# A change to a kernel

A Trainium2 kernel in Tile for eight cores. Each change is traced through the code before it is run; then its result is given, and at the end why.

## The inputs

From the reference program:

~~~python
kernel_name = 'mk_flamingo_gated_d2_seqx_r8_370c61'
~~~

The reference program's inputs, by name, type and shape, before any split over the cores:

~~~text
x: bfloat16 [64, 64, 128]
ctx_1024: bfloat16 [64, 64, 128]
g_xattn: bfloat16 [2]
g_ffn: bfloat16 [2]
L0_xattn_wq_w: bfloat16 [128, 128]
L0_xattn_wq_b: bfloat16 [128]
L0_xattn_wk_w: bfloat16 [128, 128]
L0_xattn_wk_b: bfloat16 [128]
L0_xattn_wv_w: bfloat16 [128, 128]
L0_xattn_wv_b: bfloat16 [128]
L0_xattn_wo_w: bfloat16 [128, 128]
L0_xattn_wo_b: bfloat16 [128]
L0_ffn_Wg: bfloat16 [128, 8]
L0_ffn_W1: bfloat16 [8, 128, 256]
L0_ffn_W2: bfloat16 [8, 128, 256]
L0_ffn_W3: bfloat16 [8, 256, 128]
L1_xattn_w_sim: bfloat16 [384]
L1_xattn_b_sim: bfloat16 [1]
L1_xattn_W_qv: bfloat16 [512, 128]
L1_xattn_b_qv: bfloat16 [128]
L1_ffn_Wg: bfloat16 [8, 128]
L1_ffn_bg: bfloat16 [8]
L1_ffn_W1: bfloat16 [8, 64, 128]
L1_ffn_W2: bfloat16 [8, 128, 64]
~~~

## The kernel

This version passes the check below.

~~~python
import numpy as np
import concourse.tile as tile
from concourse import bass, mybir
BF = mybir.dt.bfloat16
F16 = mybir.dt.float16
F32 = mybir.dt.float32
AF = mybir.ActivationFunctionType
OP = mybir.AluOpType
AX = mybir.AxisListType
PIECES = [(0, 1), (2, 3)]
def input_shard_spec():
    s = (("core_a", "core_b", "hbm"), None, None)
    return {"x": s, "ctx_1024": s}
def _head_masks():
    d = np.arange(128)
    return np.stack([((d % 32) // 8 == j) for j in range(4)], 1).astype(np.float32)
def kernel(tc: tile.TileContext, ins: dict, outs: list) -> None:
    nc = tc.nc
    out = outs[0]
    mask_d = nc.inline_tensor(_head_masks(), name="mask_d")
    with (
        tc.sbuf_pool(name="w", bufs=1) as W,
        tc.sbuf_pool(name="work", bufs=2) as K,
        tc.psum_pool(name="ps", bufs=2) as PS,
    ):
        def wt(shape, dt, name):
            return W.tile(shape, dt, name=name)
        def kt(shape, dt, name, bufs=2):
            return K.tile(shape, dt, name=name, tag=name, bufs=bufs)
        NB = {"S": 3, "t": 2, "m": 2, "y": 1}
        def bank(tag, shape, dt=F32):
            return PS.tile(list(shape), dt, name="ps_" + tag, tag=tag, bufs=NB[tag])
        x_sb = wt([128, 4, 128], BF, "x_sb")
        c_sb = wt([128, 4, 128], BF, "c_sb")
        w4 = [wt([128, 128], BF, "w4_%d" % i) for i in range(4)]
        msk = wt([128, 4], F32, "msk")
        bcol = wt([128, 4], BF, "bcol")
        rows = wt([11, 128], BF, "rows")
        gts = wt([128, 4], BF, "gts")
        bgb = wt([128, 8], BF, "bgb")
        W1 = wt([128, 8, 256], BF, "W1")
        W2 = wt([128, 8, 256], BF, "W2")
        W3 = wt([128, 8, 2, 128], BF, "W3")
        Wg0 = wt([128, 8], BF, "Wg0")
        Wqv = wt([128, 4, 128], BF, "Wqv")
        V1 = wt([128, 4, 128], BF, "V1")
        V2 = wt([128, 8, 64], BF, "V2")
        bqv = wt([128, 128], BF, "bqv")
        xv = ins["x"][:, :, :].rearrange("b t d -> (b t) d").rearrange("(i p) d -> p i d", p=128)
        cv = ins["ctx_1024"][:, :, :].rearrange("b t d -> (b t) d").rearrange("(i p) d -> p i d", p=128)
        L0 = "L0_xattn_"
        nc.sync.dma_start(out=x_sb[:], in_=xv)
        nc.scalar.dma_start(out=w4[0][:], in_=ins[L0 + "wk_w"][:, :])
        nc.sync.dma_start(out=c_sb[:], in_=cv)
        nc.scalar.dma_start(out=w4[2][:], in_=ins[L0 + "wq_w"][:, :])
        with nc.allow_non_contiguous_dma("bias columns"):
            for i, k in enumerate(["wq_b", "wk_b", "wv_b", "wo_b"]):
                eng = nc.sync if i < 2 else nc.scalar
                eng.dma_start(out=bcol[:, i:i + 1], in_=ins[L0 + k][:].unsqueeze(1), allow_slow_non_contiguous=True)
        nc.sync.dma_start(out=msk[:], in_=mask_d[:, :])
        nc.scalar.dma_start(out=w4[1][:], in_=ins[L0 + "wv_w"][:, :])
        nc.scalar.dma_start(out=w4[3][:], in_=ins[L0 + "wo_w"][:, :])
        nc.sync.dma_start(out=gts[:, 0:2], in_=ins["g_xattn"][:].unsqueeze(0).to_broadcast([128, 2]))
        nc.sync.dma_start(out=gts[:, 2:4], in_=ins["g_ffn"][:].unsqueeze(0).to_broadcast([128, 2]))
        nc.sync.dma_start(out=Wg0[:], in_=ins["L0_ffn_Wg"][:, :])
        for q in range(2):
            e = slice(4 * q, 4 * q + 4)
            nc.sync.dma_start(out=W1[:, e, :], in_=ins["L0_ffn_W1"][e].rearrange("e c h -> c e h"))
            nc.sync.dma_start(out=W2[:, e, :], in_=ins["L0_ffn_W2"][e].rearrange("e c h -> c e h"))
            nc.sync.dma_start(out=W3[:, e].rearrange("p e k c -> p (e k) c"),
                              in_=ins["L0_ffn_W3"][e].rearrange("e (k p) c -> p (e k) c", p=128))
        nc.sync.dma_start(out=V1[:], in_=ins["L1_ffn_W1"][:, :, :].rearrange("e r d -> (e r) d").rearrange("(k p) d -> p k d", p=128))
        nc.sync.dma_start(out=V2[:], in_=ins["L1_ffn_W2"][:, :, :].rearrange("e d r -> d e r"))
        nc.sync.dma_start(out=rows[0:3, :], in_=ins["L1_xattn_w_sim"][:].rearrange("(a d) -> a d", d=128))
        nc.sync.dma_start(out=rows[3:11, :], in_=ins["L1_ffn_Wg"][:, :])
        nc.sync.dma_start(out=bqv[:], in_=ins["L1_xattn_b_qv"][:].unsqueeze(0).to_broadcast([128, 128]))
        nc.sync.dma_start(out=bgb[:], in_=ins["L1_ffn_bg"][:].unsqueeze(0).to_broadcast([128, 8]))
        nc.sync.dma_start(out=Wqv[:], in_=ins["L1_xattn_W_qv"][:, :].rearrange("(k p) c -> p k c", p=128))
        def identity(dt, name):
            t = wt([128, 128], dt, name)
            nc.gpsimd.memset(t[:], 0.0)
            nc.gpsimd.affine_select(out=t[:], in_=t[:], compare_op=OP.not_equal, fill=1.0, base=0,
                                    pattern=[[-1, 128]], channel_multiplier=1)
            return t
        idb = identity(BF, "idb")
        idh = identity(F16, "idh")
        mhalf = wt([128, 2], F32, "mhalf")
        nc.gpsimd.memset(mhalf[:], -0.5)
        Vbd = wt([128, 4, 16, 2, 9], BF, "Vbd")
        nc.gpsimd.memset(Vbd[:], 0.0)
        nc.gpsimd.memset(Vbd[0:64, :, :, 0, 8:9], 1.0)
        nc.gpsimd.memset(Vbd[64:128, :, :, 1, 8:9], 1.0)
        idf = identity(F32, "idf")
        onesh = wt([128, 128], F16, "onesh")
        nc.gpsimd.memset(onesh[:], 1.0)
        Abd = wt([128, 4, 128], F16, "Abd")
        nc.gpsimd.memset(Abd[:], 0.0)
        Bbd = wt([128, 4, 2], F16, "Bbd")
        nc.gpsimd.memset(Bbd[:], 0.0)
        tg = wt([128, 4], F32, "tg")
        nc.scalar.activation(tg[:], gts[:], AF.Tanh)
        bc = wt([128, 4], F32, "bc")
        nc.vector.tensor_copy(bc[:], bcol[:])
        wT = [wt([128, 128], BF, "wT_%d" % i) for i in range(4)]
        def wtrans(i, ev):
            p = bank("t", (128, 128), BF)
            nc.tensor.transpose(p[:], w4[i][:], idb[:])
            ev(wT[i][:], p[:])
        cT = wt([128, 512], BF, "cT")
        KT = wt([128, 512], F16, "KT")
        def prep_k():
            wtrans(0, nc.scalar.copy)
            p = bank("t", (128, 512), BF)
            for i in range(4):
                nc.tensor.transpose(p[:, i * 128:(i + 1) * 128], c_sb[:, i, :], idb[:])
            nc.scalar.copy(cT[:], p[:])
            wtrans(2, nc.scalar.copy)
            p = bank("m", (128, 512))
            nc.tensor.matmul(p[:], wT[0][:], cT[:], start=True, stop=True)
            nc.scalar.activation(KT[:], p[:], AF.Identity, bias=bc[:, 1:2])
        def prep_v():
            wtrans(1, nc.scalar.copy)
            wtrans(3, nc.scalar.copy)
            p = bank("m", (128, 4, 16, 8))
            for i in range(4):
                nc.tensor.matmul(p[:, i].rearrange("p h d -> p (h d)"), cT[:, i * 128:(i + 1) * 128], wT[1][:], start=True, stop=True)
            for i in range(4):
                for b in range(2):
                    s = slice(64 * b, 64 * b + 64)
                    nc.scalar.copy(Vbd[s, i, :, b, 0:8], p[s, i])
        xr = wt([128, 4, 128], F32, "xr")
        def prep_xr():
            p = bank("m", (128, 128))
            nc.tensor.matmul(p[:], bcol[:, 2:3].to_broadcast([128, 128]), wT[3][:], start=True, stop=False)
            nc.tensor.matmul(p[:], bcol[:, 3:4].to_broadcast([128, 128]), idb[:], start=False, stop=True)
            t = kt([128, 128], F32, "t_b")
            nc.scalar.activation(t[:], p[:], AF.Copy, scale=tg[:, 0:1])
            for i in range(4):
                nc.gpsimd.tensor_tensor(xr[:, i, :], t[:], x_sb[:, i, :], OP.add)
        def layernorm(src, name, nt):
            st = kt([128, nt, 6], F32, "ln_st")
            mv = kt([128, nt, 2], F32, "ln_mv")
            for i in range(nt):
                nc.vector.bn_stats(st[:, i, :], src[i])
                nc.vector.bn_aggr(mv[:, i, :], st[:, i, :])
            ve = kt([128, nt], F32, "ln_ve")
            nc.vector.tensor_scalar(ve[:], mv[:, :, 1], 1e-5, None, OP.add)
            rs = kt([128, nt], F32, "ln_rs")
            nc.gpsimd.tensor_tensor(rs[:], ve[:], mhalf[:, 0:nt], OP.pow)
            y = kt([128, nt, 128], F16, name)
            for i in range(nt):
                nc.vector.tensor_scalar(y[:, i, :], src[i], mv[:, i, 0:1], rs[:, i:i + 1], OP.subtract, OP.mult)
            return y
        def transposed(y, name, nt, ev):
            p = bank("t", (128, nt * 128), F16)
            for i in range(nt):
                nc.tensor.transpose(p[:, i * 128:(i + 1) * 128], y[:, i, :], idh[:])
            r = kt([128, nt * 128], F16, name)
            ev(r[:], p[:])
            return r, p
        def route(lg, nt):
            t8 = kt([128, nt, 8], F32, "rt_t8")
            for i in range(nt):
                nc.vector.max(t8[:, i, :], lg[:, i, :])
            d = kt([128, nt], F32, "rt_d")
            nc.vector.tensor_tensor(d[:], t8[:, :, 0], t8[:, :, 1], OP.subtract)
            th = kt([128, nt], F32, "rt_th")
            nc.scalar.activation(th[:], d[:], AF.Tanh, scale=0.5)
            a = kt([128, nt, 8], F32, "rt_a")
            b = kt([128, nt, 8], F32, "rt_b")
            sh = [128, nt, 8]
            nc.vector.tensor_tensor(a[:], lg[:], t8[:, :, 1:2].to_broadcast(sh), OP.is_ge)
            nc.vector.tensor_tensor(b[:], lg[:], t8[:, :, 0:1].to_broadcast(sh), OP.is_ge)
            nc.vector.tensor_scalar(a[:], a[:], 0.5, None, OP.mult)
            nc.vector.tensor_tensor(b[:], b[:], a[:], OP.subtract)
            nc.vector.tensor_tensor(b[:], b[:], th[:].unsqueeze(2).to_broadcast(sh), OP.mult)
            C = kt([128, nt, 8], F16, "rt_C")
            nc.vector.tensor_tensor(C[:], a[:], b[:], OP.add)
            return C
        x1 = wt([128, 4, 128], F32, "x1")
        def attn_q(ts):
            nt = len(ts)
            n = nt * 128
            xn = layernorm([x_sb[:, t, :] for t in ts], "xn", nt)
            xT, _ = transposed(xn, "xT", nt, nc.vector.tensor_copy)
            p = bank("m", (128, n))
            nc.tensor.matmul(p[:], wT[2][:], xT[:], start=True, stop=True)
            Q = kt([128, n], F16, "Q")
            nc.scalar.activation(Q[:], p[:], AF.Identity, bias=bc[:, 0:1])
            Qm = kt([128, 4, n], F16, "Qm")
            for j in range(4):
                nc.vector.tensor_scalar(Qm[:, j, :], Q[:], msk[:, j:j + 1], None, OP.mult)
            return Qm
        def attn_s(ts, Qm):
            nt = len(ts)
            Ps = []
            for g in range(4):
                S = bank("S", (128, nt, 256))
                r = slice(32 * g, 32 * g + 32)
                for i, t in enumerate(ts):
                    for b in range(2):
                        nc.tensor.matmul(
                            S[64 * b:64 * b + 64, i, :],
                            KT[r, t * 128 + b * 64:t * 128 + b * 64 + 64],
                            Qm[r, :, i * 128 + b * 64:i * 128 + b * 64 + 64],
                            start=True, stop=True)
                P = kt([128, nt, 256], BF, "P", bufs=8)
                nc.scalar.activation(P[:], S[:], AF.Exp, scale=float(1 / np.sqrt(8.0)))
                Ps.append(P)
            return Ps
        def attn_o(ts, Ps):
            nt = len(ts)
            at = kt([64, 2 * nt, 128], F16, "at")
            for i, t in enumerate(ts):
                O = bank("m", (64, 16, 2, 9))
                for h in range(16):
                    nc.tensor.matmul(O[:, h].rearrange("p b n -> p (b n)"),
                                     Ps[h // 4][:, i, 64 * (h % 4):64 * (h % 4) + 64],
                                     Vbd[:, t, h].rearrange("p b n -> p (b n)"),
                                     start=True, stop=True)
                rs = kt([64, 16, 2], F32, "rs")
                nc.vector.reciprocal(rs[:], O[:, :, :, 8])
                nc.vector.tensor_tensor(
                    at[:, 2 * i:2 * i + 2, :].rearrange("p b (h d) -> p h b d", d=8),
                    O[:, :, :, 0:8], rs[:].unsqueeze(3).to_broadcast([64, 16, 2, 8]), OP.mult)
            p = bank("t", (128, nt * 128), F16)
            for b in range(2 * nt):
                nc.tensor.transpose(p[:, 64 * b:64 * b + 64], at[:, b, :], idh[0:64, 0:64])
            aT = kt([128, nt * 128], F16, "aT")
            nc.scalar.copy(aT[:], p[:])
            p = bank("m", (128, nt, 128))
            for i in range(nt):
                nc.tensor.matmul(p[:, i], aT[:, i * 128:(i + 1) * 128], wT[3][:], start=True, stop=True)
            s = slice(ts[0], ts[0] + nt)
            nc.vector.scalar_tensor_tensor(x1[:, s, :], p[:], tg[:, 0:1], xr[:, s, :], OP.mult, OP.add)
        def ffn0_pre(ts):
            nt = len(ts)
            y = layernorm([x1[:, t, :] for t in ts], "hn", nt)
            hT, _ = transposed(y, "hT", nt, nc.vector.tensor_copy)
            p = bank("m", (128, nt, 8))
            for i in range(nt):
                nc.tensor.matmul(p[:, i], hT[:, i * 128:(i + 1) * 128], Wg0[:], start=True, stop=True)
            lg = kt([128, nt, 8], F32, "lg")
            nc.vector.tensor_copy(lg[:], p[:])
            return hT, route(lg, nt)
        x2 = wt([128, 4, 128], F32, "x2")
        def ffn0(ts, hT, C):
            nt = len(ts)
            n = nt * 128
            eu = 2 // nt
            xc = kt([128, 8, n], F16, "xc")
            cs = kt([128, 8, n], F16, "cs")
            ne = 4 // nt
            for e0 in range(0, 8, ne):
                cb = bank("t", (128, ne, n))
                for k in range(ne):
                    for i in range(nt):
                        nc.tensor.matmul(cb[:, k, i * 128:(i + 1) * 128],
                                         C[:, i, e0 + k:e0 + k + 1].to_broadcast([128, 128]), idh[:],
                                         start=True, stop=True)
                nc.scalar.copy(cs[:, e0:e0 + ne], cb[:])
                for k in range(ne):
                    nc.gpsimd.tensor_tensor(xc[:, e0 + k], hT[:], cs[:, e0 + k], OP.mult)
            y = bank("y", (128, nt, 128))
            for e0 in range(0, 8, eu):
                h = bank("S", (128, eu, 2, n))
                for f in range(eu):
                    for k in range(2):
                        nc.tensor.matmul(h[:, f, k], W1[:, e0 + f, k * 128:(k + 1) * 128], hT[:], start=True, stop=True)
                s = kt([128, eu, 2, n], BF, "s", bufs=4)
                nc.scalar.activation(s[:], h[:], AF.Silu)
                g = bank("S", (128, eu, 2, n))
                for f in range(eu):
                    for k in range(2):
                        nc.tensor.matmul(g[:, f, k], W2[:, e0 + f, k * 128:(k + 1) * 128], xc[:, e0 + f, :], start=True, stop=True)
                m = kt([128, eu, 2, n], BF, "mm", bufs=3)
                nc.vector.tensor_tensor(m[:], s[:], g[:], OP.mult)
                for f in range(eu):
                    e = e0 + f
                    for i in range(nt):
                        for k in range(2):
                            nc.tensor.matmul(y[:, i], m[:, f, k, i * 128:(i + 1) * 128], W3[:, e, k, :],
                                             start=(e == 0 and i == 0 and k == 0), stop=(e == 7 and k == 1),
                                             skip_group_check=True)
            for i, t in enumerate(ts):
                nc.vector.scalar_tensor_tensor(x2[:, t, :], y[:, i], tg[:, 2:3], x1[:, t, :], OP.mult, OP.add)
        V1T = wt([128, 4, 128], BF, "V1T")
        V2T = wt([128, 4, 128], BF, "V2T")
        rcol = wt([128, 11], F32, "rcol")
        rcolb = wt([128, 11], BF, "rcolb")
        tbq = wt([128, 128], F32, "tbq")
        tg2 = wt([128, 1], F32, "tg2")
        bgf = wt([128, 8], F32, "bgf")
        def late_weights():
            p = bank("t", (128, 4, 128), BF)
            for i in range(4):
                nc.tensor.transpose(p[:, i, :], V1[:, i, :], idb[:])
            nc.scalar.copy(V1T[:], p[:])
            p = bank("t", (128, 4, 128), BF)
            for i in range(4):
                nc.tensor.transpose(p[:, i, :], V2[:, 2 * i:2 * i + 2, :].rearrange("p e r -> p (e r)"), idb[:])
            nc.scalar.copy(V2T[:], p[:])
            p = bank("t", (128, 11), BF)
            nc.tensor.transpose(p[:], rows[:], idb[0:11, 0:11])
            nc.scalar.copy(rcol[:], p[:])
            nc.gpsimd.tensor_copy(rcolb[:], rcol[:])
            nc.gpsimd.tensor_scalar(tbq[:], bqv[:], tg[:, 1:2], 1.0, OP.mult, OP.mult)
            nc.gpsimd.tensor_scalar(tg2[:], tg[:, 3:4], 2.0, 1.0, OP.mult, OP.mult)
            nc.gpsimd.tensor_copy(bgf[:], bgb[:])
        x3 = wt([128, 4, 128], F32, "x3")
        def bidaf(ts):
            nt = len(ts)
            n = nt * 128
            xb = kt([128, nt, 128], F32, "xb")
            for i, t in enumerate(ts):
                nc.gpsimd.tensor_tensor(xb[:, i], x2[:, t, :], tbq[:], OP.add)
            en = layernorm([x2[:, t, :] for t in ts], "en", nt)
            eT, pT = transposed(en, "eT", nt, nc.vector.tensor_copy)
            ew = kt([128, n], F16, "ew")
            nc.scalar.activation(ew[:], pT[:], AF.Identity, scale=rcol[:, 2:3], bias=rcol[:, 1:2])
            S = bank("m", (128, nt, 80))
            for i, t in enumerate(ts):
                for b in range(2):
                    col = i * 128 + b * 64
                    nc.tensor.matmul(S[64 * b:64 * b + 64, i, 0:64], ew[:, col:col + 64],
                                     cT[:, t * 128 + b * 64:t * 128 + b * 64 + 64], start=True, stop=True)
                nc.tensor.matmul(S[:, i, 64:65], eT[:, i * 128:(i + 1) * 128], rcolb[:, 0:1], start=True, stop=True)
            nm = kt([128, nt], F32, "nm")
            nc.vector.tensor_reduce(nm[:], S[:, :, 0:64], AX.X, OP.max, negate=True)
            rm = kt([128, nt], F32, "rm")
            nc.vector.tensor_tensor(rm[:], S[:, :, 64], nm[:], OP.subtract)
            sm = kt([128, nt], F32, "sm")
            for i, t in enumerate(ts):
                for b in range(2):
                    s = slice(64 * b, 64 * b + 64)
                    nc.scalar.activation(Abd[s, t, 64 * b:64 * b + 64], S[s, i, 0:64], AF.Exp,
                                         bias=nm[s, i:i + 1], accum_out=sm[s, i:i + 1])
            rc = kt([128, nt], F32, "rc")
            nc.vector.reciprocal(rc[:], sm[:])
            dg = kt([128, nt, 128], F16, "dg")
            p = bank("t", (128, n))
            for i, t in enumerate(ts):
                nc.vector.tensor_scalar(dg[:, i], idh[:], rc[:, i:i + 1], None, OP.mult)
                nc.tensor.matmul(p[:, i * 128:(i + 1) * 128], Abd[:, t], dg[:, i], start=True, stop=True)
            AT = kt([128, n], F16, "AT")
            nc.scalar.copy(AT[:], p[:])
            p = bank("m", (128, n))
            for i, t in enumerate(ts):
                nc.tensor.matmul(p[:, i * 128:(i + 1) * 128], c_sb[:, t, :], AT[:, i * 128:(i + 1) * 128], start=True, stop=True)
            hq = kt([128, n], F16, "hq")
            nc.scalar.copy(hq[:], p[:])
            F2 = kt([128, n], F16, "F2")
            nc.vector.tensor_tensor(F2[:], eT[:], hq[:], OP.mult)
            p = bank("t", (nt, 2, 64))
            nc.tensor.transpose(p[:].rearrange("p b i -> p (b i)"), rm[:], idf[:])
            m2 = kt([nt, 2], F32, "m2")
            nc.vector.reduce_max(m2[:], p[:], AX.X)
            rb = kt([nt, 2, 64], F32, "rb")
            nc.vector.tensor_tensor(rb[:], p[:], m2[:].unsqueeze(2).to_broadcast([nt, 2, 64]), OP.subtract)
            nc.scalar.activation(rb[:], rb[:], AF.Exp)
            p = bank("t", (128, nt))
            nc.tensor.transpose(p[:], rb[:].rearrange("p b i -> p (b i)"), idf[0:nt, 0:nt])
            for b in range(2):
                s = slice(64 * b, 64 * b + 64)
                nc.vector.tensor_copy(Bbd[s, ts[0]:ts[0] + nt, b], p[s, :])
            p = bank("t", (128, 2, nt, 2))
            for i, t in enumerate(ts):
                nc.tensor.matmul(p[:, 0, i], en[:, i, :], Bbd[:, t, :], start=True, stop=True)
                nc.tensor.matmul(p[:, 1, i], onesh[:], Bbd[:, t, :], start=True, stop=True)
            rsum = kt([128, nt, 2], F32, "rsum")
            nc.vector.reciprocal(rsum[:], p[:, 1])
            hc = kt([128, nt, 2], F16, "hc")
            nc.vector.tensor_tensor(hc[:], p[:, 0], rsum[:], OP.mult)
            F3 = kt([128, n], F16, "F3")
            nc.vector.tensor_tensor(F3[:].rearrange("p (b i) -> p b i", i=64), eT[:].rearrange("p (b i) -> p b i", i=64),
                                    hc[:].rearrange("p i b -> p (i b)").unsqueeze(2).to_broadcast([128, 2 * nt, 64]), OP.mult)
            z = bank("m", (128, nt, 128))
            for i in range(nt):
                for k, f in enumerate([eT, hq, F2, F3]):
                    nc.tensor.matmul(z[:, i], f[:, i * 128:(i + 1) * 128], Wqv[:, k, :], start=(k == 0), stop=(k == 3))
            for i, t in enumerate(ts):
                nc.vector.scalar_tensor_tensor(x3[:, t, :], z[:, i], tg[:, 1:2], xb[:, i], OP.mult, OP.add)
        xo = wt([128, 4, 128], BF, "xo")
        def ffn1(ts):
            nt = len(ts)
            n = nt * 128
            nb = 4 // nt
            y = layernorm([x3[:, t, :] for t in ts], "hn4", nt)
            hT, _ = transposed(y, "hT4", nt, nc.vector.tensor_copy)
            p = bank("m", (128, nt, 8))
            for i in range(nt):
                nc.tensor.matmul(p[:, i], hT[:, i * 128:(i + 1) * 128], rcolb[:, 3:11], start=True, stop=True)
            lg = kt([128, nt, 8], F32, "lg")
            nc.vector.tensor_tensor(lg[:], p[:], bgf[:].unsqueeze(1).to_broadcast([128, nt, 8]), OP.add)
            ge = []
            for q in range(0, 4, nb):
                h = bank("S", (128, nb, n))
                for k in range(nb):
                    nc.tensor.matmul(h[:, k], V1T[:, q + k, :], hT[:], start=True, stop=True)
                g = kt([128, nb, n], BF, "ge", bufs=4)
                nc.scalar.activation(g[:], h[:], AF.Gelu)
                ge.append(g)
            C = route(lg, nt)
            yp = bank("y", (128, nt, 128))
            for q in range(0, 4, nb):
                gb = bank("S", (128, nb, n))
                for k in range(nb):
                    e = 2 * (q + k)
                    for i in range(nt):
                        for f in range(2):
                            nc.tensor.matmul(gb[64 * f:64 * f + 64, k, i * 128:(i + 1) * 128],
                                             C[:, i, e + f:e + f + 1].to_broadcast([128, 64]), idh[:],
                                             start=True, stop=True)
                hg = kt([128, nb, n], BF, "hgm")
                nc.vector.tensor_tensor(hg[:], ge[q // nb][:], gb[:], OP.mult)
                for i in range(nt):
                    for k in range(nb):
                        nc.tensor.matmul(yp[:, i], hg[:, k, i * 128:(i + 1) * 128], V2T[:, q + k, :],
                                         start=(q == 0 and i == 0 and k == 0), stop=(q + k == 3),
                                         skip_group_check=True)
            for i, t in enumerate(ts):
                nc.vector.scalar_tensor_tensor(xo[:, t, :], yp[:, i], tg2[:], x3[:, t, :], OP.mult, OP.add)
        prep_k()
        Qs = [attn_q(ts) for ts in PIECES]
        prep_v()
        prep_xr()
        Pp = [attn_s(ts, q) for ts, q in zip(PIECES, Qs)]
        for ts, p in zip(PIECES, Pp):
            attn_o(ts, p)
        late_weights()
        pre = [ffn0_pre(ts) for ts in PIECES]
        for ts, a in zip(PIECES, pre):
            ffn0(ts, *a)
        for ts in PIECES:
            bidaf(ts)
        every = [wt([128, 8, len(ts) * 128], BF, "every%d" % i) for i, ts in enumerate(PIECES)]
        ov = out[:, :, :].rearrange("b t d -> (b t) d").rearrange("(r i p) d -> p r i d", p=128, i=4)
        with tc.collective(replica_groups=[list(range(8))], shared_outs=[e[:] for e in every], sems=len(PIECES)) as cc:
            for k, ts in enumerate(PIECES):
                ffn1(ts)
                nt = len(ts)
                inc = cc.remote_dma_broadcast_einops(
                    every[k][:], xo[:, ts[0]:ts[0] + nt, :].rearrange("p i d -> p (i d)"),
                    remote_sem=cc.sems[k], repeat="R p f -> S p R f")
                cc.wait_inc(cc.sems[k], inc, acquire=[every[k][:]])
                for i, t in enumerate(ts):
                    nc.sync.dma_start(out=ov[:, :, t], in_=every[k][:, :, i * 128:(i + 1) * 128])
~~~

## The check

Each version is built for the chip and then run in the instruction-level simulator with its race detector on. The run must end, and the outputs must be finite and agree with the reference within bounds. A version can fail by a data race, a semaphore race, a deadlock, NaN or inf, wrong values, a read of memory that it has not written, or a refusal by the build. The simulator fills memory that was never written with NaN and refuses most reads of bytes that still belong to an earlier tile. Tile gives a tile its slot at its first write; tiles of one tag take their slots in the order in which the code first writes them, while other ready work may be reordered; a deadlock over slots is found when the kernel is built. The race detector takes semaphore waits and drains, with what follows from them, as order. Queue order serves between TensorE's matmuls and transposes, except in the row-tile case below; on another engine it does not order a compute instruction's write after an earlier compute instruction's read, whatever the distance. It also counts as data races, when nothing orders them, two engines on one PSUM bank and 32-partition quadrant, reads included; two matmuls from different row tiles of one tiling mode into one bank and quadrant; and two Pool instructions in which different Q7 cores both read or both write the same 16 partitions, the cores being counted from each operand's start partition. A wait on an engine's compute instruction covers its earlier compute instructions. Most reads of SBUF or PSUM bytes last written under another tensor's name are refused, padding included.

## Change 1, to the kernel above

~~~diff
--- before.py
+++ after.py
@@ -13,7 +13,8 @@
     return {"x": s, "ctx_1024": s}
 def _head_masks():
     d = np.arange(128)
-    return np.stack([((d % 32) // 8 == j) for j in range(4)], 1).astype(np.float32)
+    return np.concatenate([np.stack([((d % 32) // 8 == j) for j in range(4)], 1),
+                           np.stack([(d // 8 == h) for h in range(16)], 1)], 1).astype(np.float32)
 def kernel(tc: tile.TileContext, ins: dict, outs: list) -> None:
     nc = tc.nc
     out = outs[0]
@@ -33,8 +34,8 @@
         x_sb = wt([128, 4, 128], BF, "x_sb")
         c_sb = wt([128, 4, 128], BF, "c_sb")
         w4 = [wt([128, 128], BF, "w4_%d" % i) for i in range(4)]
-        msk = wt([128, 4], F32, "msk")
-        bcol = wt([128, 4], BF, "bcol")
+        msk = wt([128, 20], F32, "msk")
+        brow = wt([4, 128], BF, "brow")
         rows = wt([11, 128], BF, "rows")
         gts = wt([128, 4], BF, "gts")
         bgb = wt([128, 8], BF, "bgb")
@@ -49,20 +50,41 @@
         xv = ins["x"][:, :, :].rearrange("b t d -> (b t) d").rearrange("(i p) d -> p i d", p=128)
         cv = ins["ctx_1024"][:, :, :].rearrange("b t d -> (b t) d").rearrange("(i p) d -> p i d", p=128)
         L0 = "L0_xattn_"
+        def identity(dt, name):
+            t = wt([128, 128], dt, name)
+            nc.gpsimd.memset(t[:], 0.0)
+            nc.gpsimd.affine_select(out=t[:], in_=t[:], compare_op=OP.not_equal, fill=1.0, base=0,
+                                    pattern=[[-1, 128]], channel_multiplier=1)
+            return t
+        idp = wt([128, 64], F16, "idp")
+        warm = wt([128, 512], BF, "warm")
+        nc.vector.memset(warm[:], 0.0)
+        wact = wt([128, 1], F32, "wact")
+        nc.scalar.activation(wact[:], warm[:, 0:1], AF.Exp)
         nc.sync.dma_start(out=x_sb[:], in_=xv)
         nc.scalar.dma_start(out=w4[0][:], in_=ins[L0 + "wk_w"][:, :])
         nc.sync.dma_start(out=c_sb[:], in_=cv)
         nc.scalar.dma_start(out=w4[2][:], in_=ins[L0 + "wq_w"][:, :])
-        with nc.allow_non_contiguous_dma("bias columns"):
-            for i, k in enumerate(["wq_b", "wk_b", "wv_b", "wo_b"]):
-                eng = nc.sync if i < 2 else nc.scalar
-                eng.dma_start(out=bcol[:, i:i + 1], in_=ins[L0 + k][:].unsqueeze(1), allow_slow_non_contiguous=True)
         nc.sync.dma_start(out=msk[:], in_=mask_d[:, :])
+        idb = identity(BF, "idb")
+        for i, k in enumerate(["wk_b", "wq_b", "wv_b", "wo_b"]):
+            (nc.gpsimd if i < 2 else nc.sync).dma_start(out=brow[i:i + 1, :], in_=ins[L0 + k][:].unsqueeze(0))
+        idh = identity(F16, "idh")
+        mhalf = wt([128, 2], F32, "mhalf")
+        nc.gpsimd.memset(mhalf[:], -0.5)
+        Vbd = wt([128, 4, 16, 2, 9], BF, "Vbd")
+        nc.vector.memset(Vbd[:], 0.0)
+        nc.vector.memset(Vbd[0:64, :, :, 0, 8:9], 1.0)
+        nc.vector.memset(Vbd[64:128, :, :, 1, 8:9], 1.0)
+        onesh = wt([128, 128], F16, "onesh")
+        nc.vector.memset(onesh[:], 1.0)
+        Bbd = wt([128, 4, 2], F16, "Bbd")
+        nc.vector.memset(Bbd[:], 0.0)
         nc.scalar.dma_start(out=w4[1][:], in_=ins[L0 + "wv_w"][:, :])
         nc.scalar.dma_start(out=w4[3][:], in_=ins[L0 + "wo_w"][:, :])
+        nc.sync.dma_start(out=Wg0[:], in_=ins["L0_ffn_Wg"][:, :])
         nc.sync.dma_start(out=gts[:, 0:2], in_=ins["g_xattn"][:].unsqueeze(0).to_broadcast([128, 2]))
         nc.sync.dma_start(out=gts[:, 2:4], in_=ins["g_ffn"][:].unsqueeze(0).to_broadcast([128, 2]))
-        nc.sync.dma_start(out=Wg0[:], in_=ins["L0_ffn_Wg"][:, :])
         for q in range(2):
             e = slice(4 * q, 4 * q + 4)
             nc.sync.dma_start(out=W1[:, e, :], in_=ins["L0_ffn_W1"][e].rearrange("e c h -> c e h"))
@@ -76,31 +98,16 @@
         nc.sync.dma_start(out=bqv[:], in_=ins["L1_xattn_b_qv"][:].unsqueeze(0).to_broadcast([128, 128]))
         nc.sync.dma_start(out=bgb[:], in_=ins["L1_ffn_bg"][:].unsqueeze(0).to_broadcast([128, 8]))
         nc.sync.dma_start(out=Wqv[:], in_=ins["L1_xattn_W_qv"][:, :].rearrange("(k p) c -> p k c", p=128))
-        def identity(dt, name):
-            t = wt([128, 128], dt, name)
-            nc.gpsimd.memset(t[:], 0.0)
-            nc.gpsimd.affine_select(out=t[:], in_=t[:], compare_op=OP.not_equal, fill=1.0, base=0,
-                                    pattern=[[-1, 128]], channel_multiplier=1)
-            return t
-        idb = identity(BF, "idb")
-        idh = identity(F16, "idh")
-        mhalf = wt([128, 2], F32, "mhalf")
-        nc.gpsimd.memset(mhalf[:], -0.5)
-        Vbd = wt([128, 4, 16, 2, 9], BF, "Vbd")
-        nc.gpsimd.memset(Vbd[:], 0.0)
-        nc.gpsimd.memset(Vbd[0:64, :, :, 0, 8:9], 1.0)
-        nc.gpsimd.memset(Vbd[64:128, :, :, 1, 8:9], 1.0)
         idf = identity(F32, "idf")
-        onesh = wt([128, 128], F16, "onesh")
-        nc.gpsimd.memset(onesh[:], 1.0)
-        Abd = wt([128, 4, 128], F16, "Abd")
-        nc.gpsimd.memset(Abd[:], 0.0)
-        Bbd = wt([128, 4, 2], F16, "Bbd")
-        nc.gpsimd.memset(Bbd[:], 0.0)
+        for b in range(2):
+            s = slice(64 * b, 64 * b + 64)
+            nc.gpsimd.tensor_copy(idp[s, :], idh[s, s])
+        wp = bank("t", (128, 512))
+        for i in range(8):
+            nc.tensor.matmul(wp[:], warm[:, 0:128], warm[:], start=True, stop=True)
         tg = wt([128, 4], F32, "tg")
-        nc.scalar.activation(tg[:], gts[:], AF.Tanh)
         bc = wt([128, 4], F32, "bc")
-        nc.vector.tensor_copy(bc[:], bcol[:])
+        bcb = wt([128, 4], BF, "bcb")
         wT = [wt([128, 128], BF, "wT_%d" % i) for i in range(4)]
         def wtrans(i, ev):
             p = bank("t", (128, 128), BF)
@@ -110,29 +117,33 @@
         KT = wt([128, 512], F16, "KT")
         def prep_k():
             wtrans(0, nc.scalar.copy)
+            wtrans(2, nc.scalar.copy)
             p = bank("t", (128, 512), BF)
             for i in range(4):
                 nc.tensor.transpose(p[:, i * 128:(i + 1) * 128], c_sb[:, i, :], idb[:])
             nc.scalar.copy(cT[:], p[:])
-            wtrans(2, nc.scalar.copy)
+            p = bank("t", (128, 4), BF)
+            nc.tensor.transpose(p[:], brow[:], idb[0:4, 0:4])
+            nc.vector.tensor_copy(bc[:], p[:])
+            nc.gpsimd.tensor_copy(bcb[:], bc[:])
             p = bank("m", (128, 512))
             nc.tensor.matmul(p[:], wT[0][:], cT[:], start=True, stop=True)
-            nc.scalar.activation(KT[:], p[:], AF.Identity, bias=bc[:, 1:2])
+            nc.scalar.activation(KT[:], p[:], AF.Identity, bias=bc[:, 0:1])
         def prep_v():
-            wtrans(1, nc.scalar.copy)
-            wtrans(3, nc.scalar.copy)
+            wtrans(1, nc.vector.tensor_copy)
+            wtrans(3, nc.vector.tensor_copy)
             p = bank("m", (128, 4, 16, 8))
             for i in range(4):
                 nc.tensor.matmul(p[:, i].rearrange("p h d -> p (h d)"), cT[:, i * 128:(i + 1) * 128], wT[1][:], start=True, stop=True)
-            for i in range(4):
-                for b in range(2):
-                    s = slice(64 * b, 64 * b + 64)
-                    nc.scalar.copy(Vbd[s, i, :, b, 0:8], p[s, i])
+            for b in range(2):
+                s = slice(64 * b, 64 * b + 64)
+                nc.vector.tensor_copy(Vbd[s, :, :, b, 0:8], p[s])
         xr = wt([128, 4, 128], F32, "xr")
         def prep_xr():
+            nc.scalar.activation(tg[:], gts[:], AF.Tanh)
             p = bank("m", (128, 128))
-            nc.tensor.matmul(p[:], bcol[:, 2:3].to_broadcast([128, 128]), wT[3][:], start=True, stop=False)
-            nc.tensor.matmul(p[:], bcol[:, 3:4].to_broadcast([128, 128]), idb[:], start=False, stop=True)
+            nc.tensor.matmul(p[:], bcb[:, 2:3].to_broadcast([128, 128]), wT[3][:], start=True, stop=False)
+            nc.tensor.matmul(p[:], bcb[:, 3:4].to_broadcast([128, 128]), idb[:], start=False, stop=True)
             t = kt([128, 128], F32, "t_b")
             nc.scalar.activation(t[:], p[:], AF.Copy, scale=tg[:, 0:1])
             for i in range(4):
@@ -162,20 +173,18 @@
             t8 = kt([128, nt, 8], F32, "rt_t8")
             for i in range(nt):
                 nc.vector.max(t8[:, i, :], lg[:, i, :])
+            a = kt([128, nt, 8], F32, "rt_a")
+            c = kt([128, nt, 8], F32, "rt_c")
+            sh = [128, nt, 8]
             d = kt([128, nt], F32, "rt_d")
-            nc.vector.tensor_tensor(d[:], t8[:, :, 0], t8[:, :, 1], OP.subtract)
-            th = kt([128, nt], F32, "rt_th")
-            nc.scalar.activation(th[:], d[:], AF.Tanh, scale=0.5)
-            a = kt([128, nt, 8], F32, "rt_a")
-            b = kt([128, nt, 8], F32, "rt_b")
-            sh = [128, nt, 8]
-            nc.vector.tensor_tensor(a[:], lg[:], t8[:, :, 1:2].to_broadcast(sh), OP.is_ge)
-            nc.vector.tensor_tensor(b[:], lg[:], t8[:, :, 0:1].to_broadcast(sh), OP.is_ge)
-            nc.vector.tensor_scalar(a[:], a[:], 0.5, None, OP.mult)
-            nc.vector.tensor_tensor(b[:], b[:], a[:], OP.subtract)
-            nc.vector.tensor_tensor(b[:], b[:], th[:].unsqueeze(2).to_broadcast(sh), OP.mult)
+            nc.vector.tensor_tensor(d[:], t8[:, :, 0], t8[:, :, 1], OP.add)
+            for i in range(nt):
+                nc.vector.tensor_scalar(a[:, i, :], lg[:, i, :], t8[:, i, 1:2], 0.5, OP.is_ge, OP.mult)
+            nc.vector.scalar_tensor_tensor(c[:], d[:].unsqueeze(2).to_broadcast(sh), -0.5, lg[:], OP.mult, OP.add)
+            th = kt([128, nt, 8], F32, "rt_th")
+            nc.scalar.activation(th[:], c[:], AF.Tanh)
             C = kt([128, nt, 8], F16, "rt_C")
-            nc.vector.tensor_tensor(C[:], a[:], b[:], OP.add)
+            nc.vector.scalar_tensor_tensor(C[:], th[:], 1.0, a[:], OP.add, OP.mult)
             return C
         x1 = wt([128, 4, 128], F32, "x1")
         def attn_q(ts):
@@ -186,7 +195,7 @@
             p = bank("m", (128, n))
             nc.tensor.matmul(p[:], wT[2][:], xT[:], start=True, stop=True)
             Q = kt([128, n], F16, "Q")
-            nc.scalar.activation(Q[:], p[:], AF.Identity, bias=bc[:, 0:1])
+            nc.scalar.activation(Q[:], p[:], AF.Identity, bias=bc[:, 1:2])
             Qm = kt([128, 4, n], F16, "Qm")
             for j in range(4):
                 nc.vector.tensor_scalar(Qm[:, j, :], Q[:], msk[:, j:j + 1], None, OP.mult)
@@ -242,39 +251,42 @@
                 nc.tensor.matmul(p[:, i], hT[:, i * 128:(i + 1) * 128], Wg0[:], start=True, stop=True)
             lg = kt([128, nt, 8], F32, "lg")
             nc.vector.tensor_copy(lg[:], p[:])
-            return hT, route(lg, nt)
+            return y, hT, route(lg, nt)
         x2 = wt([128, 4, 128], F32, "x2")
-        def ffn0(ts, hT, C):
+        def ffn0(ts, hn, hT, C):
             nt = len(ts)
             n = nt * 128
+            ne = 4 // nt
             eu = 2 // nt
-            xc = kt([128, 8, n], F16, "xc")
-            cs = kt([128, 8, n], F16, "cs")
-            ne = 4 // nt
-            for e0 in range(0, 8, ne):
-                cb = bank("t", (128, ne, n))
-                for k in range(ne):
-                    for i in range(nt):
-                        nc.tensor.matmul(cb[:, k, i * 128:(i + 1) * 128],
-                                         C[:, i, e0 + k:e0 + k + 1].to_broadcast([128, 128]), idh[:],
-                                         start=True, stop=True)
-                nc.scalar.copy(cs[:, e0:e0 + ne], cb[:])
-                for k in range(ne):
-                    nc.gpsimd.tensor_tensor(xc[:, e0 + k], hT[:], cs[:, e0 + k], OP.mult)
-            y = bank("y", (128, nt, 128))
+            ss = []
             for e0 in range(0, 8, eu):
                 h = bank("S", (128, eu, 2, n))
                 for f in range(eu):
                     for k in range(2):
                         nc.tensor.matmul(h[:, f, k], W1[:, e0 + f, k * 128:(k + 1) * 128], hT[:], start=True, stop=True)
-                s = kt([128, eu, 2, n], BF, "s", bufs=4)
+                s = kt([128, eu, 2, n], BF, "s", bufs=16)
                 nc.scalar.activation(s[:], h[:], AF.Silu)
-                g = bank("S", (128, eu, 2, n))
+                ss.append(s)
+            dgc = kt([128, nt, 8, 128], F16, "dgc")
+            xc = kt([128, 8, n], F16, "xc")
+            for e0 in range(0, 8, ne):
+                for i in range(nt):
+                    nc.gpsimd.tensor_tensor(dgc[:, i, e0:e0 + ne], idh[:].unsqueeze(1).to_broadcast([128, ne, 128]),
+                                            C[:, i, e0:e0 + ne].unsqueeze(2).to_broadcast([128, ne, 128]), OP.mult)
+                cb = bank("t", (128, ne, n))
+                for i in range(nt):
+                    for k in range(ne):
+                        nc.tensor.matmul(cb[:, k, i * 128:(i + 1) * 128], hn[:, i, :], dgc[:, i, e0 + k],
+                                         start=True, stop=True)
+                nc.scalar.copy(xc[:, e0:e0 + ne], cb[:])
+            y = bank("y", (128, nt, 128))
+            for e0 in range(0, 8, eu):
+                g = bank("m", (128, eu, 2, n))
                 for f in range(eu):
                     for k in range(2):
                         nc.tensor.matmul(g[:, f, k], W2[:, e0 + f, k * 128:(k + 1) * 128], xc[:, e0 + f, :], start=True, stop=True)
                 m = kt([128, eu, 2, n], BF, "mm", bufs=3)
-                nc.vector.tensor_tensor(m[:], s[:], g[:], OP.mult)
+                nc.vector.tensor_tensor(m[:], ss[e0 // eu][:], g[:], OP.mult)
                 for f in range(eu):
                     e = e0 + f
                     for i in range(nt):
@@ -330,23 +342,25 @@
             rm = kt([128, nt], F32, "rm")
             nc.vector.tensor_tensor(rm[:], S[:, :, 64], nm[:], OP.subtract)
             sm = kt([128, nt], F32, "sm")
-            for i, t in enumerate(ts):
+            ea = kt([128, nt, 64], F16, "ea")
+            for i, t in enumerate(ts):
+                nc.scalar.activation(ea[:, i], S[:, i, 0:64], AF.Exp, bias=nm[:, i:i + 1], accum_out=sm[:, i:i + 1])
+            rc = kt([128, nt], F32, "rc")
+            nc.vector.reciprocal(rc[:], sm[:])
+            dg = kt([128, nt, 64], F16, "dg")
+            p = bank("t", (128, nt, 64))
+            for i, t in enumerate(ts):
+                nc.vector.tensor_scalar(dg[:, i], idp[:], rc[:, i:i + 1], None, OP.mult)
                 for b in range(2):
                     s = slice(64 * b, 64 * b + 64)
-                    nc.scalar.activation(Abd[s, t, 64 * b:64 * b + 64], S[s, i, 0:64], AF.Exp,
-                                         bias=nm[s, i:i + 1], accum_out=sm[s, i:i + 1])
-            rc = kt([128, nt], F32, "rc")
-            nc.vector.reciprocal(rc[:], sm[:])
-            dg = kt([128, nt, 128], F16, "dg")
-            p = bank("t", (128, n))
-            for i, t in enumerate(ts):
-                nc.vector.tensor_scalar(dg[:, i], idh[:], rc[:, i:i + 1], None, OP.mult)
-                nc.tensor.matmul(p[:, i * 128:(i + 1) * 128], Abd[:, t], dg[:, i], start=True, stop=True)
-            AT = kt([128, n], F16, "AT")
-            nc.scalar.copy(AT[:], p[:])
+                    nc.tensor.matmul(p[s, i], ea[s, i], dg[s, i], start=True, stop=True)
+            AT = kt([128, nt, 64], F16, "AT")
+            nc.vector.tensor_copy(AT[:], p[:])
             p = bank("m", (128, n))
             for i, t in enumerate(ts):
-                nc.tensor.matmul(p[:, i * 128:(i + 1) * 128], c_sb[:, t, :], AT[:, i * 128:(i + 1) * 128], start=True, stop=True)
+                for b in range(2):
+                    s = slice(64 * b, 64 * b + 64)
+                    nc.tensor.matmul(p[:, i * 128 + 64 * b:i * 128 + 64 * b + 64], c_sb[s, t, :], AT[s, i], start=True, stop=True)
             hq = kt([128, n], F16, "hq")
             nc.scalar.copy(hq[:], p[:])
             F2 = kt([128, n], F16, "F2")
@@ -420,24 +434,30 @@
                                          skip_group_check=True)
             for i, t in enumerate(ts):
                 nc.vector.scalar_tensor_tensor(xo[:, t, :], yp[:, i], tg2[:], x3[:, t, :], OP.mult, OP.add)
+        A, B = PIECES
+        qa = attn_q(A)
         prep_k()
-        Qs = [attn_q(ts) for ts in PIECES]
+        pa = attn_s(A, qa)
+        qb = attn_q(B)
         prep_v()
         prep_xr()
-        Pp = [attn_s(ts, q) for ts, q in zip(PIECES, Qs)]
-        for ts, p in zip(PIECES, Pp):
-            attn_o(ts, p)
+        attn_o(A, pa)
+        pb = attn_s(B, qb)
+        fa = ffn0_pre(A)
+        attn_o(B, pb)
         late_weights()
-        pre = [ffn0_pre(ts) for ts in PIECES]
-        for ts, a in zip(PIECES, pre):
-            ffn0(ts, *a)
-        for ts in PIECES:
-            bidaf(ts)
+        ffn0(A, *fa)
+        fb = ffn0_pre(B)
+        ffn0(B, *fb)
+        bidaf(A)
+        ffn1(A)
+        bidaf(B)
         every = [wt([128, 8, len(ts) * 128], BF, "every%d" % i) for i, ts in enumerate(PIECES)]
         ov = out[:, :, :].rearrange("b t d -> (b t) d").rearrange("(r i p) d -> p r i d", p=128, i=4)
         with tc.collective(replica_groups=[list(range(8))], shared_outs=[e[:] for e in every], sems=len(PIECES)) as cc:
             for k, ts in enumerate(PIECES):
-                ffn1(ts)
+                if k:
+                    ffn1(ts)
                 nt = len(ts)
                 inc = cc.remote_dma_broadcast_einops(
                     every[k][:], xo[:, ts[0]:ts[0] + nt, :].rearrange("p i d -> p (i d)"),
~~~

### Trace

1. The diff, hunk by hunk.
 - `_head_masks` goes from 4 to 20 columns, and `msk` becomes `[128, 20]`.
 - `bcol` is replaced by `brow` `[4, 128]`, filled by four row DMAs in the order wk, wq, wv, wo.
 - `identity` moves up. `idp`, `warm`, `wact` are new, `Abd` goes, and the `Vbd`, `onesh`, `Bbd` memsets move to Vector.
 - A warm-up: eight matmuls into `wp`, tag "t".
 - `prep_k`: `wtrans(2)` moves earlier; a `brow` transpose writes `bc` and `bcb`. KT's bias becomes `bc[:, 0:1]`.
 - `prep_v`: evacuations on Vector, and two `Vbd` copies instead of eight.
 - `prep_xr`: the Tanh into `tg` moves in; `bcb` replaces `bcol`.
 - `route`: a new formula. `attn_q`: bias `bc[:, 1:2]`.
 - `ffn0`: all Silu first, "s" with 16 bufs, new `dgc`, and `g` moves to tag "m".
 - `bidaf`: `ea`, `dg`, `AT` are 64 wide, with 64-partition contractions.
 - Main sequence: reordered; `attn_q(A)` now stands before `prep_k()`, and `ffn1(A)` before the collective.

2. Masks. The stacks are `[128, 4]` and `[128, 16]`, joined on axis 1 to `[128, 20]`, which is the shape of `msk`. `attn_q` reads only columns 0 to 3, whose content is unchanged. This closes.

3. Bias rows. Do the columns match their readers? `brow` row 0 is wk, row 1 wq, row 2 wv, row 3 wo. After the transpose, `bc` column 0 is wk (KT), column 1 is wq (Q), and `bcb` columns 2 and 3 are wv and wo. All readers agree on the index. The transpose takes `[4, 128]` with `idb[0:4, 0:4]` into a BF bank `(128, 4)`; both operands start at partition 0. The values are right once they exist; when they exist is taken up in step 9.

4. Warm-up. `warm` is memset before `wact` reads it and before the matmuls. `wp` is never read, and each matmul has `start=True`. Zeros times zeros are finite. `idp` copies `idh[0:64, 0:64]` and `idh[64:128, 64:128]`, both written by `identity` before, each output on its own input's partitions. `affine_select` and the copy are both Pool instructions with core k on its own partitions. This closes.

5. `Vbd`. The memset is over the whole tile, then the ones at column 8, then the copies from `p[s]`, shape `[64, 4, 16, 8]`, into `Vbd[s, :, :, b, 0:8]`, also `[64, 4, 16, 8]`. All three writers are on Vector in program order over tracked tiles, and `attn_o(A)` comes after `prep_v`. This closes.

6. `route`. With l1 and l2 the two largest, `d` = l1 + l2 and `c` = lg − d/2. For the top entry this is (l1 − l2)/2, for the second its negative. `a` is 0.5 where lg ≥ l2, else 0. `C` = (1 + tanh(c))·a = sigmoid(±(l1 − l2)), and 0 elsewhere. The old code gave 0.5·(1 + tanh((l1 − l2)/2)) for the top entry: the same. This closes on the algebra.

7. `ffn0`. With nt = 2, `ne` = 2, `eu` = 1. `ss` holds 8 tiles of 1 KiB per piece against 16 slots, so no slot is needed before its last reader. `cb` = hn_i^T · diag(C): contraction over tokens, output channel by token, which equals the old `hT` times the broadcast gate. `cb` is 2·256 fp32 = 2 KiB, one bank. `g` is `(128, 1, 2, 256)` fp32 = 2 KiB under "m" with 2 slots. The y group keeps its single `start` at e = 0, i = 0, k = 0. The banks remain 3 + 2 + 2 + 1 = 8. `dgc` is written on Pool from SBUF only. This closes.

8. `bidaf`. Softmax first: `ea[s, i]` (64 rows) against `dg[s, i]` into `p[s, i]`. For b = 0 the operands are at row tile 0 and the output at partitions 0–63; for b = 1, row tile 64 and output 64–127. Different quadrants, so no clash. Next the `hq` bank:
 `nc.tensor.matmul(p[:, i * 128 + 64 * b:i * 128 + 64 * b + 64], c_sb[s, t, :], AT[s, i], start=True, stop=True)`.
 Here the contraction is over `s`: partitions 0–63 for b = 0, 64–127 for b = 1. The output is `p[:, ...]`, all 128 partitions, in one "m" bank of 256 fp32. Trip i = 0: b = 0 writes columns 0–63 from row tile 0, b = 1 writes columns 64–127 from row tile 64. Is queue order enough? The Trainium skill's page on PSUM states that two TensorE writes from different row tiles of one tiling mode into one bank × quadrant collide, disjoint columns or not, and the race rules exempt row tiles from queue order. No wait stands between the two matmuls, as both operands are ready together. This is a data race at four matmuls per piece, and it is real if the run reaches `bidaf(A)`.

9. The main sequence.
 `qa = attn_q(A)` is the first call, and `prep_k()` follows it. `attn_q` contains
 `nc.tensor.matmul(p[:], wT[2][:], xT[:], start=True, stop=True)` and
 `nc.scalar.activation(Q[:], p[:], AF.Identity, bias=bc[:, 1:2])`.
 Who has written `wT[2]` by then? The only writer is `ev(wT[i][:], p[:])` in `wtrans(2, nc.scalar.copy)`, called from `prep_k` alone. Who has written `bc`? Only `nc.vector.tensor_copy(bc[:], p[:])`, also in `prep_k`; the former copy from `bcol` at top level is deleted. So both tiles are read by code that precedes their first write.

10. Can reordering rescue it? Dependencies are recorded in the order in which the code writes the instructions. The read of `wT[2]` has no earlier writer to depend on, and the later `wtrans(2)` becomes a write after that read, so it must come behind it. The read thus never gets the weight. The tile gets its slot at its first write, so at the read it has none. Whether the builder stops there, or the simulator reads the NaN fill, the cause is the same: memory never written. The old order, `prep_k()` then `attn_q`, had the writers in front.

11. The remaining order. `attn_s(A)` follows `prep_k`, so KT exists. `prep_xr` writes `tg` and `xr` before `attn_o(A)`. `late_weights` precedes `bidaf` and `ffn1`; `tg2` and `rcolb` are written there. Of `x1`, `ffn0_pre(A)` reads only `x1[:, 0:2]`, written by `attn_o(A)`. `ffn1(A)` precedes the collective and writes `xo[:, 0:2]`; inside it, k = 0 skips `ffn1` and broadcasts those bytes. These close.

12. Weighing. Two faults stand. The read of `wT[2]` and `bc` before their only writes holds on every schedule and lies in the first call, so it is met at the build or in the first layer. The row-tile race of step 8 lies in the second layer, far later. A build report of a cycle between the slot and its reader is a less likely naming of the same first fault, and NaN another. The forecast is a failure by a read of memory that was never written.

Verdict before the run: it reads memory that it has not written, or goes out of bounds (chance of passing: 3 in 100).

### Result

The version read memory that it had not written, or went out of bounds.

~~~text
concourse.bass_interp.WorkerFailure: Worker process crashed during simulation: 1 (exit code 1), 2 (exit code 1), 3 (exit code 1), 4 (exit code 1), 5 (exit code 1), 6 (exit code 1), 7 (exit code 1), 8 (exit code 1)
Worker 1 raised RuntimeError: Attempt to read data for sbuf tensor wT_2_195 (id: 40) accessed memory that's uninitialized
(The other workers' errors are in this exception's `raised`, and on stderr.)
~~~

## Trying a fix

Step 9 found it: `wT_2_195` is `wT[2]`, read by `attn_q(A)` before `prep_k()` writes it; `bc` is equally early. Swapping the calls supplies both. Step 8's separate row-tile race is mended too, by one "m" bank per half `b`.

~~~diff
--- before.py
+++ after.py
@@ -357,11 +357,11 @@
             AT = kt([128, nt, 64], F16, "AT")
             nc.vector.tensor_copy(AT[:], p[:])
-            p = bank("m", (128, n))
-            for i, t in enumerate(ts):
-                for b in range(2):
-                    s = slice(64 * b, 64 * b + 64)
-                    nc.tensor.matmul(p[:, i * 128 + 64 * b:i * 128 + 64 * b + 64], c_sb[s, t, :], AT[s, i], start=True, stop=True)
             hq = kt([128, n], F16, "hq")
-            nc.scalar.copy(hq[:], p[:])
+            for b in range(2):
+                s = slice(64 * b, 64 * b + 64)
+                p = bank("m", (128, nt, 64))
+                for i, t in enumerate(ts):
+                    nc.tensor.matmul(p[:, i], c_sb[s, t, :], AT[s, i], start=True, stop=True)
+                nc.scalar.copy(hq[:].rearrange("p (i b j) -> p i b j", b=2, j=64)[:, :, b], p[:])
             F2 = kt([128, n], F16, "F2")
             nc.vector.tensor_tensor(F2[:], eT[:], hq[:], OP.mult)
@@ -436,6 +436,6 @@
                 nc.vector.scalar_tensor_tensor(xo[:, t, :], yp[:, i], tg2[:], x3[:, t, :], OP.mult, OP.add)
         A, B = PIECES
+        prep_k()
         qa = attn_q(A)
-        prep_k()
         pa = attn_s(A, qa)
         qb = attn_q(B)
~~~

With `prep_k()` first, `wT[2]` and `bc` have writers before their readers. Each "m" bank in the `hq` part now receives one row tile, and its copy stands between it and the next user of the slot. The tag keeps two slots, and `S` has had its last read by then. The remaining risks are the strided view of `hq` and a hidden fault among the many other changed lines, such as the partition-64 Pool copy into `idp`. Chance of passing: 77 in 100.

The patched version passed the check.

The run confirms that the patched version passes; it was not run on a chip. The call swap cures the unwritten reads. It gives up only the place of `attn_q(A)` before `prep_k()` in the code's order. The `hq` hunk costs a second scalar copy per piece. No run tested it alone, so its need rests on the check's row-tile rule and not on a run. Moving `wtrans(2, nc.scalar.copy)` and the `brow` transpose with its `bc` copy in front would also supply the writers.

## Why change 1 failed

Tile records dependencies in the order in which the code writes the instructions, and the simulator refuses most reads of bytes never written, here the matmul's read of `wT[2]`. The rule comes from that order and the check. Before the change, `prep_k()` stood in front of every `attn_q` call and wrote `wT[2]`, and the top-level `nc.vector.tensor_copy(bc[:], bcol[:])` wrote `bc` before any call. The change moved the calls and also moved the write of `bc` into `prep_k`. A chip would be harmed too: nothing in the program orders the write before the read, so Q would be built from whatever SBUF held.

The trace in hindsight. Step 9 decided it. Step 10's "has no earlier writer to depend on" gives the mechanism, and its doubt about where the stop would come is settled: the build went through, and the simulator refused the read.

Step 8's second fault, row tiles 0 and 64 writing one "m" bank on the same quadrants, was never run by itself. The patched version does not have it: each half `b` has its own "m" tile, and the four `hq` matmuls per piece are split two and two.

One clause of step 4 does not hold: "both Pool instructions with core k on its own partitions". The cores are counted from the operand's start partition, so in the copy into `idp[64:128, :]` core 0 serves partitions 64–79, which core 4 served in `affine_select`. The step's conclusion stands, since the patched version keeps those lines and passed. Recounted: 20 mask columns, `cb` and `g` at 2 KiB each, 8 banks.

To carry over. When a change moves calls or writes in a Tile kernel, list the tiles that the affected calls read and check that the code writes the bytes they read earlier; Tile orders a read after writes already traced, not after a later one.
